# Transformer layer: windowed attention, dense FFN and top-1 routed experts

A Trainium2 kernel in Tile, and a series of changes to it. Each change is traced through the code, then its result is given.

Generators in `plans` emit the trace in slices: `build` always advances the one with the smallest time, and `need` makes it poll until keys are in `self.done`. `phase_a` normalizes x and stores q, k and v to DRAM; `smaxes` finds window maxima, and `units` computes the 129-key softmax and value products, with `norm` dividing into the `ah` and `al` tiles. `dense1` to `dense3` apply the output projection and the feed-forward network, while `route` sorts tokens into expert tiles of 256 rows and `moe` multiplies each tile by one expert's weights from `weD`. The matmuls of `mm3` are three F32R products of high and low halves. Tile generates the semaphores; slots of pool `q` and of three PSUM pools are shared by tag, and within a tag tiles are first written in trace order.

## The inputs

The reference program's inputs, by name, type and shape:

~~~text
L0_attn_x: float32 [8, 1024, 256]
L0_attn_Wq: float32 [256, 256]
L0_attn_bq: float32 [256]
L0_attn_Wk: float32 [256, 256]
L0_attn_bk: float32 [256]
L0_attn_Wv: float32 [256, 256]
L0_attn_bv: float32 [256]
L0_attn_Wo: float32 [256, 256]
L0_attn_bo: float32 [256]
L0_attn_g1: float32 [256]
L0_attn_b1: float32 [256]
L0_attn_W1: float32 [256, 1024]
L0_attn_c1: float32 [1024]
L0_attn_W2: float32 [1024, 256]
L0_attn_c2: float32 [256]
L0_attn_g2: float32 [256]
L0_attn_b2: float32 [256]
L0_ffn_gate_w: float32 [8, 256]
L0_ffn_expert_w: float32 [8, 256, 256]
~~~

## The kernel

This version passes the check below.

~~~python
from contextlib import ExitStack, nullcontext
import numpy as np
import concourse.bass as bass
import concourse.tile as tile
from concourse import mybir
from concourse.ap import dram_disjoint_views
from concourse.masks import make_identity
F32 = mybir.dt.float32
F32R = mybir.dt.float32r
F16 = mybir.dt.float16
BF16 = mybir.dt.bfloat16
I32 = mybir.dt.int32
AF = mybir.ActivationFunctionType
ALU = mybir.AluOpType
AX = mybir.AxisListType
PSUM = bass.MemoryType.PSUM
DRAM = bass.MemoryType.DRAM
P = 128
NB = 8
S = 1024
T = NB * S
D = 256
FFN = 1024
E = 8
G = 512
NG = T // G
TS, TSB = 256, 8
NS = (T + E * (TS - 1)) // TS
QS = 16.0
SS = 4.0 * QS * QS
EPS = 1e-5
TCARGS = dict(schedule_with_timeline_sim=True)
LAG, PTB = 3, 4
QN, QB, Q8B, MB, XSB, NNB = 12, 2, 1, 1, 2, 1
PO = [0.0] * 10
TL = 0.1
GO = 0.0
W1T = 0.0
X0, XA, MOA, GL = 1, "avav", 1, "v" * 8
ACC = dict(pst="st")
WEB = 1
DQ = ()
GC, GFB = "avavavav", 3
PS = dict(acc=4, st=2, z=2)
XNB = 2
TA, TAT, TD, PD = 0.096, 0.7, 1.344, 0.97
TSU, DSU, TZ, DZ = 0.1, 0.075, 0.8, 0.1
TW, DW = 2.0, 0.1
DSC, TM, DM = 0.0637, 3.632, 2.2
ND, DL = 5, 0.0976
class Net:
    def __init__(self, tc, a):
        self.tc, self.nc, self.a = tc, tc.nc, a
        self.uid = 0
    def name(self, s):
        self.uid += 1
        return f"{s}_{self.uid}"
    def dq(self, n):
        return self.nc.scalar if n in DQ else self.nc.sync
    def order(self, ins):
        return self.tc.issue_after(ins.ins) if ins is not None else nullcontext()
    def split(self, dst_h, dst_l, src, scale=None, eng=None):
        nc = self.nc
        if scale is None:
            nc.scalar.activation(dst_h, src, AF.Copy)
            (eng or nc.vector).tensor_tensor(dst_l, src, dst_h.bitcast(F32), ALU.subtract)
        else:
            nc.scalar.activation(dst_h, src, AF.Copy, scale=scale)
            nc.vector.scalar_tensor_tensor(dst_l, src, scale, dst_h.bitcast(F32), ALU.mult, ALU.subtract)
    def mm3(self, out, lh, ll, rh, rl, first, last):
        nc = self.nc
        for i, (x, y) in enumerate(((lh, rh), (lh, rl), (ll, rh))):
            nc.tensor.matmul(out, x, y, start=first and i == 0, stop=last and i == 2)
    def consts(self):
        nc, a, c = self.nc, self.a, self.c
        self.ident = c.tile([P, P], F32, name="ident", tag="ident")
        make_identity(nc, self.ident)
        self.mhalf = c.tile([P, 4], F32, name="mhalf", tag="mhalf")
        nc.gpsimd.memset(self.mhalf, -0.5)
        self.fill0 = nc.gpsimd.to_reg(0.0)
        qb = c.tile([P, 4], F32, name="qb", tag="qb")
        for i, n in enumerate(("bq", "bk")):
            nc.sync.dma_start(qb[:, 2 * i : 2 * i + 2], a[n].rearrange("(c p) -> p c", p=P), allow_slow_non_contiguous=True)
        self.qb = c.tile([P, 4], F32, name="qbs", tag="qbs")
        nc.vector.tensor_scalar(self.qb, qb, QS, None, ALU.mult)
    def stage(self, n, src):
        t = self.q.tile([P, *src.shape[1:]], F32, name=self.name(n), tag="ah", bufs=2)
        self.nc.sync.dma_start(t, src)
        return t
    def load_qkv(self):
        a = self.a
        w = self.q.tile([P, 2, 2, 512 + 264], F32R, name="wA", tag="gh", bufs=1)
        self.wqk = [w[:, i, :, :512] for i in range(2)]
        self.wvg = [w[:, i, :, 512:] for i in range(2)]
        for i, n in enumerate(("Wq", "Wk")):
            t = self.stage(n, a[n].rearrange("(c p) m -> p c m", p=P))
            self.split(*(x[:, :, 256 * i : 256 * i + 256] for x in self.wqk), t, QS)
        t = self.stage("Wv", a["Wv"].rearrange("(c p) m -> p c m", p=P))
        self.split(*(x[:, :, :256] for x in self.wvg), t)
        t = self.stage("gT", a["gateT"].rearrange("(c p) m -> p c m", p=P))
        self.split(*(x[:, :, 256:] for x in self.wvg), t)
        self.xhl = self.q.tile([P, 2, 2, 2, G], F32R, name="xhl", tag="gl", bufs=1)
        kc = self.q.tile([2, S], F16, name="kc", tag="al", bufs=2)
        self.nc.gpsimd.memset(kc, SS)
        self.nc.sync.dma_start(self.kcD, kc)
        self.done.add("kc")
        self.qhi = self.q.tile([P, 4, G], F16, name="qhi", tag="hh", bufs=1)
        self.qlo = self.q.tile([P, 4, G], F16, name="qlo", tag="hl", bufs=1)
    def pair(self, n, k, m):
        return [self.c.tile([P, k, m], F32R, name=n + x, tag=n + x) for x in "hl"]
    def setup(self):
        nc, a, c = self.nc, self.a, self.c
        def bc(n, ap):
            t = c.tile([P, D], F32, name=n, tag=n)
            nc.sync.dma_start(t, ap.unsqueeze(0).to_broadcast([P, D]))
            return t
        def col(n, ap, k):
            t = c.tile([P, k], F32, name=n, tag=n)
            nc.sync.dma_start(t, ap.rearrange("(c p) -> p c", p=P), allow_slow_non_contiguous=True)
            return t
        self.onesr = c.tile([2, P], F32R, name="onesr", tag="onesr")
        o1 = self.q.tile([2, P], F32, name="o1", tag="al", bufs=2)
        nc.gpsimd.memset(o1, 1.0)
        nc.vector.tensor_copy(self.onesr, o1)
        def biasrow(n, src):
            t = self.q.tile([1, 2, D], F32R, name=n, tag="al", bufs=2)
            self.split(t[:, 0, :], t[:, 1, :], src)
            d = self.dr.tile([2, D], F32, name=n + "D", tag=n + "D")
            nc.sync.dma_start(d.rearrange("a f -> (a f)").unsqueeze(0), t.rearrange("p a f -> p (a f)").bitcast(F32))
            r = c.tile([2, D], F32R, name=n + "r", tag=n + "r")
            nc.sync.dma_start(r.bitcast(F32), d)
            return r
        self.g1b, self.g2b, self.b2b = bc("g1b", a["g1"]), bc("g2b", a["g2"]), bc("b2b", a["b2"])
        self.hmasks()
        yield
        bvc = col("bvc", a["bv"], 2)
        wo = self.stage("Wo", a["Wo"].rearrange("(c p) m -> p c m", p=P))
        pb = self.acc("pbo")
        for cc in range(2):
            nc.tensor.matmul(pb[:1, :D], bvc[:, cc : cc + 1], wo[:, cc, :], start=cc == 0, stop=cc == 1)
        row = self.q.tile([1, 2, D], F32, name="row", tag="ah", bufs=2)
        nc.sync.dma_start(row[:, 0, :], a["bo"].unsqueeze(0))
        nc.vector.tensor_tensor(row[:, 0, :], pb[:1, :D], row[:, 0, :], ALU.add)
        self.bor = biasrow("bor", row[:, 0, :])
        row2 = self.q.tile([1, 2, D], F32, name="row2", tag="ah", bufs=2)
        nc.sync.dma_start(row2[:, 0, :], a["b1"].unsqueeze(0))
        nc.sync.dma_start(row2[:, 1, :], a["c2"].unsqueeze(0))
        nc.vector.tensor_tensor(row2[:, 0, :], row2[:, 0, :], row2[:, 1, :], ALU.add)
        self.b1c2 = biasrow("b1c2", row2[:, 0, :])
        yield
        t = self.q.tile([P, 2, D], F32, name="wop", tag="ah", bufs=2)
        src = a["Wo"].rearrange("(c p o r) m -> c o p r m", p=4, o=2, r=16)
        for o in range(2):
            for cc in range(2):
                nc.sync.dma_start(t[64 * o : 64 * o + 64, cc, :], src[cc, o])
        self.wo = self.pair("wo", 2, D)
        self.split(*self.wo, t, eng=nc.gpsimd)
        yield
        g1c, b1c, c1c = col("g1c", a["g1"], 2), col("b1c", a["b1"], 2), col("c1c", a["c1"], 8)
        self.w1 = self.pair("w1", 2, FFN)
        self.c1 = c.tile([P, 8], F32, name="c1x", tag="c1x")
        for cc in range(2):
            w1 = self.stage("W1", a["W1"][cc * P : cc * P + P])
            pc = self.acc("pc1")
            for f in range(8):
                nc.tensor.matmul(pc[:, f : f + 1], w1[:, f * P : f * P + P], b1c[:, cc : cc + 1], start=True, stop=True)
            nc.vector.tensor_tensor(self.c1, pc[:, :8], self.c1 if cc else c1c, ALU.add)
            nc.vector.tensor_scalar(w1, w1, g1c[:, cc : cc + 1], None, ALU.mult)
            self.split(*(x[:, cc, :] for x in self.w1), w1, eng=nc.gpsimd)
            yield
        self.w2 = self.pair("w2", 8, D)
        for k in range(2):
            w2 = self.stage("W2", a["W2"][k * G : k * G + G].rearrange("(c p) m -> p c m", p=P))
            self.split(*(x[:, 4 * k : 4 * k + 4, :] for x in self.w2), w2, eng=nc.gpsimd)
            yield
        self.done.add("w")
        self.routing_consts()
        self.done.add("rc")
        yield
    def experts(self):
        nc = self.nc
        for k in range(2 * E):
            t = self.q.tile([P, D], F32, name=self.name("wef"), tag="wef", bufs=WEB)
            nc.sync.dma_start(t, self.a["expT"][k * P : k * P + P, :])
            t2 = self.q.tile([P, 2, D], F32R, name=self.name("wes"), tag="wes", bufs=WEB)
            self.split(t2[:, 0], t2[:, 1], t, eng=nc.gpsimd)
            dst = self.weD[k // 2 * P : k // 2 * P + P].rearrange("p (a b f) -> p a b f", a=2, b=2)[:, :, k % 2, :]
            self.dq("wes").dma_start(dst, t2.bitcast(F32))
            yield
        self.done.add("we")
    def zero_fill(self):
        nc = self.nc
        z = self.c.tile([P, D], F32, name="z0", tag="z0")
        nc.gpsimd.memset(z, 0.0)
        self.zt = z
        n0 = T // P
        n = NS * TS // P - n0
        for k in range(0, n, 8):
            m = min(8, n - k)
            self.zrows(slice((n0 + k) * P, (n0 + k + m) * P), m)
            yield
        self.done.add("zero")
    def zrows(self, rows, m):
        src = self.zt[:, :D].unsqueeze(1).to_broadcast([P, m, D])
        self.nc.sync.dma_start(self.xs[rows, :].rearrange("(t p) f -> p t f", p=P), src)
    def routing_consts(self):
        nc, c, q = self.nc, self.c, self.q
        def t(n, sh, dt=F32):
            return q.tile(sh, dt, name=self.name(n), tag="ah", bufs=2)
        tr = t("tr", [P, 2, P])
        nc.gpsimd.memset(tr[:, 0, :], 1.0)
        nc.gpsimd.affine_select(tr[:, 1, :], tr[:, 0, :], pattern=[[1, P]], compare_op=ALU.is_gt, fill=0.0, base=0, channel_multiplier=-1)
        self.tri = c.tile([P, P], BF16, name="tri", tag="tri")
        nc.vector.tensor_copy(self.tri, tr[:, 1, :])
        self.ones = c.tile([P, P], BF16, name="ones", tag="ones")
        nc.vector.memset(self.ones, 1.0)
        self.rev = c.tile([P, E], F32, name="rev", tag="rev")
        nc.gpsimd.iota(self.rev, pattern=[[-1, E]], base=E, channel_multiplier=0, allow_small_or_imprecise_dtypes=True)
        self.sid = c.tile([1, NS], F32, name="sid", tag="sid")
        nc.gpsimd.iota(self.sid, pattern=[[1, NS]], base=0, channel_multiplier=0, allow_small_or_imprecise_dtypes=True)
    def hmasks(self):
        nc, c, q = self.nc, self.c, self.q
        t = q.tile([P, 4, 16], I32, name="hm", tag="ah", bufs=2)
        pi, p16, jj, h16 = (t[:, i, :] for i in range(4))
        nc.gpsimd.iota(pi, pattern=[[0, 16]], base=0, channel_multiplier=1)
        nc.gpsimd.iota(jj, pattern=[[1, 16]], base=0, channel_multiplier=0)
        nc.vector.tensor_scalar(p16, pi, 15, None, ALU.bitwise_and)
        self.mask = c.tile([P, 16], I32, name="mask", tag="mask")
        nc.vector.tensor_tensor(self.mask, jj, p16, ALU.is_lt)
        nc.vector.tensor_scalar(h16, pi, 4, None, ALU.arith_shift_right)
        hm = q.tile([P, 8], F16, name="hmf", tag="ah", bufs=2)
        nc.vector.tensor_tensor(hm, h16[:, :8], jj[:, :8], ALU.is_equal)
        self.done.add("hmask")
        self.hmask = c.tile([P, 8, 16], F16, name="hmask", tag="hmask")
        nc.vector.tensor_copy(self.hmask, hm.unsqueeze(2).to_broadcast([P, 8, 16]))
    def need(self, *keys):
        while not self.done.issuperset(keys):
            yield True
    def acc(self, n):
        k = ACC.get(n, "acc")
        return getattr(self, "p" + k).tile([P, 512], F32, name=self.name(n), tag=k)
    def stats(self, r, mv, rs, ve):
        nc, q = self.nc, self.q
        st = q.tile([P, 4, 6], F32, name=self.name("st"), tag="bst", bufs=2)
        for t in range(4):
            nc.vector.bn_stats(st[:, t, :], r[:, t, :])
            nc.vector.bn_aggr(mv[:, t, :], st[:, t, :])
        nc.vector.tensor_scalar(ve, mv[:, :, 1], EPS, None, ALU.add)
        nc.gpsimd.tensor_tensor(rs, ve, self.mhalf, ALU.pow)
    def lnt(self):
        q = self.q
        return (
            q.tile([P, 4, 2], F32, name=self.name("mv"), tag="mv", bufs=4),
            q.tile([P, 4], F32, name=self.name("rs"), tag="rs", bufs=4),
            q.tile([P, 4], F32, name=self.name("ve"), tag="ve", bufs=4),
        )
    def load_x(self, g):
        x = self.q.tile([P, 4, D], F32, name=self.name("x"), tag="r", bufs=2)
        self.nc.sync.dma_start(x, self.a["x"][g * G : g * G + G].rearrange("(t p) f -> p t f", p=P))
        return x
    def phase_a(self, g):
        nc, a, q = self.nc, self.a, self.q
        b, hf = g // 2, g % 2
        x = self.x0 if X0 and g == 0 else self.load_x(g)
        mv = self.mvA[:, 4 * g : 4 * g + 4, :]
        _, rs, ve = self.lnt()
        self.stats(x, mv, rs, ve)
        xn = q.tile([P, 4, D], F32, name=self.name("xn"), tag="xn", bufs=XNB)
        if "a" in XA:
            nm = q.tile([P, 4], F32, name=self.name("nma"), tag="nm", bufs=2)
            nc.vector.scalar_tensor_tensor(nm, mv[:, :, 0], -1.0, rs, ALU.mult, ALU.mult)
        for t in range(4):
            if XA[t] == "a":
                nc.scalar.activation(xn[:, t, :], x[:, t, :], AF.Identity, bias=nm[:, t : t + 1], scale=rs[:, t : t + 1])
            else:
                nc.vector.tensor_scalar(xn[:, t, :], x[:, t, :], mv[:, t, 0:1], rs[:, t : t + 1], ALU.subtract, ALU.mult)
        sd = self.sdA[:, 4 * g : 4 * g + 4]
        nc.vector.tensor_tensor(sd, ve, rs, ALU.mult)
        nc.vector.tensor_scalar(sd, sd, 1.0, None, ALU.add)
        self.dq("xn").dma_start(self.xnD[g], xn.rearrange("p t f -> p (t f)"))
        yield
        xh, xl = self.xhl[:, g % 2, 0], self.xhl[:, g % 2, 1]
        for cc in range(2):
            pt = self.acc("pt")
            for t in range(4):
                nc.tensor.transpose(pt[:, t * P : t * P + P], xn[:, t, cc * P : cc * P + P], self.ident)
            self.split(xh[:, cc, :], xl[:, cc, :], pt)
        yield
        for m in range(4):
            pq = self.acc("pq")
            for cc in range(2):
                sl = slice(m * P, m * P + P)
                self.mm3(pq, self.wqk[0][:, cc, sl], self.wqk[1][:, cc, sl], xh[:, cc, :], xl[:, cc, :], cc == 0, cc == 1)
            hi, lo = self.qhi[:, m, :], self.qlo[:, m, :]
            nc.scalar.activation(hi, pq, AF.Identity, bias=self.qb[:, m : m + 1])
            nc.vector.scalar_tensor_tensor(lo, pq, self.qb[:, m : m + 1], hi, ALU.add, ALU.subtract)
            dst = (self.qsD if m < 2 else self.ksD)[b][m % 2]
            for r, src in enumerate((hi, lo)):
                self.dq("qk").dma_start(dst[:, 16 * r : 16 * r + 16, hf * G : hf * G + G], src)
            yield
        for t2 in range(2):
            vs = q.tile([P, 4, 2, 6, 16], F32, name=self.name("vs"), tag="wt", bufs=2)
            for o in (1, 4):
                nc.gpsimd.memset(vs[:, :, :, o, :], 1.0)
            for t in range(2):
                k = 2 * t2 + t
                pv = self.pz.tile([P, 512], F32, name=self.name("pv"), tag="z")
                for cc in range(2):
                    tt = slice(k * P, k * P + P)
                    self.mm3(pv[:, :264], xh[:, cc, tt], xl[:, cc, tt], self.wvg[0][:, cc, :], self.wvg[1][:, cc, :], cc == 0, cc == 1)
                pr = pv[:, :256].rearrange("p (u c k r) -> p u c k r", u=4, c=2, k=2)
                vr = vs[:, :, t].rearrange("p u (c k) r -> p u c k r", c=2)[:, :, :, 0:3:2, :]
                for i in range(2):
                    nc.scalar.activation(vr[:, :, i], pr[:, :, i], AF.Copy)
                nc.vector.tensor_copy(self.sc[:, 4 * g + k, :], pv[:, 256:264])
            o = hf * 4 + 2 * t2
            self.dq("v").dma_start(self.vD[b][:, :, o : o + 2, :].rearrange("u p t k -> p u (t k)"), vs.rearrange("p u t k r -> p u (t k r)"))
            if t2 == 1:
                self.done.add(("a", g))
            yield
    def routing(self):
        nc, q = self.nc, self.q
        sc = self.sc
        self.rt = 0
        def t(n, sh, dt=F32):
            self.rt += 1
            return q.tile(sh, dt, name=self.name(n), tag=("wt", "wt", "ah", "ah", "al", "al")[self.rt % 6], bufs=2)
        gh = q.tile([P, 4096], F32, name="rtA", tag="gh", bufs=1)
        gl = q.tile([P, 4096], F32, name="rtB", tag="gl", bufs=1)
        off = [0, 0]
        def al(n, which=0):
            o = off[which]
            off[which] += n
            return (gh, gl)[which][:, o : o + n]
        mx = al(64)
        nc.vector.tensor_reduce(mx, sc, AX.X, ALU.max)
        eq = al(512).rearrange("p (j e) -> p j e", e=E)
        nc.vector.tensor_tensor(eq, sc, mx.unsqueeze(2).to_broadcast([P, 64, E]), ALU.is_equal)
        rv = self.rev.unsqueeze(1).to_broadcast([P, 64, E])
        nc.vector.tensor_tensor(eq, eq, rv, ALU.mult)
        nc.vector.tensor_reduce(mx, eq, AX.X, ALU.max)
        oh = al(512).rearrange("p (j e) -> p j e", e=E)
        nc.vector.tensor_tensor(oh, mx.unsqueeze(2).to_broadcast([P, 64, E]), rv, ALU.is_equal)
        ohb = self.ohb
        nc.vector.tensor_copy(ohb, oh.rearrange("p j e -> p (j e)"))
        p1 = self.acc("p1")
        nc.tensor.matmul(p1, self.tri, ohb, start=True, stop=True)
        p2 = self.acc("p2")
        nc.tensor.matmul(p2, self.ones, ohb, start=True, stop=True)
        cu = [al(65 * E, 1).rearrange("p (j e) -> p j e", e=E) for _ in range(2)]
        nc.vector.memset(cu[0][:, 0, :], 0.0)
        nc.vector.memset(cu[1][:, 0, :], 0.0)
        nc.vector.tensor_copy(cu[0][:, 1:, :], p2.rearrange("p (j e) -> p j e", e=E))
        i, d = 0, 1
        while d < 64:
            s_, o_ = cu[i], cu[1 - i]
            nc.vector.tensor_copy(o_[:, 1 : 1 + d, :], s_[:, 1 : 1 + d, :])
            nc.vector.tensor_tensor(o_[:, 1 + d :, :], s_[:, 1 + d :, :], s_[:, 1 : 65 - d, :], ALU.add)
            i, d = 1 - i, d * 2
        cum = cu[i]
        ni = self.ni
        nc.vector.tensor_scalar(ni, cum[:, 64, :], float(TS - 1), None, ALU.add)
        nc.vector.tensor_scalar(ni, ni, TSB, None, ALU.arith_shift_right)
        en = [al(E + 1, 1), al(E + 1, 1)]
        nc.vector.memset(en[0][:, 0:1], 0.0)
        nc.vector.memset(en[1][:, 0:1], 0.0)
        nc.vector.tensor_copy(en[0][:, 1:], ni)
        k, d = 0, 1
        while d < E:
            s_, o_ = en[k], en[1 - k]
            nc.vector.tensor_copy(o_[:, 1 : 1 + d], s_[:, 1 : 1 + d])
            nc.vector.tensor_tensor(o_[:, 1 + d :], s_[:, 1 + d :], s_[:, 1 : E + 1 - d], ALU.add)
            k, d = 1 - k, d * 2
        ends = en[k]
        base = al(E, 1)
        nc.vector.tensor_scalar(base, ends[:, :E], float(TS), None, ALU.mult)
        rk = al(512).rearrange("p (j e) -> p j e", e=E)
        nc.vector.tensor_tensor(rk, p1.rearrange("p (j e) -> p j e", e=E), cum[:, :64, :], ALU.add)
        nc.vector.tensor_tensor(rk, rk, base.unsqueeze(1).to_broadcast([P, 64, E]), ALU.add)
        nc.vector.tensor_tensor(rk, rk, oh, ALU.mult)
        sf = al(64)
        nc.vector.tensor_reduce(sf, rk, AX.X, ALU.add)
        nc.vector.tensor_copy(self.slot, sf)
        ge = al(NS * E, 1)[0:1].rearrange("p (s e) -> p s e", e=E)
        nc.vector.tensor_tensor(ge, self.sid.unsqueeze(2).to_broadcast([1, NS, E]), ends[0:1, 1:].unsqueeze(1).to_broadcast([1, NS, E]), ALU.is_ge)
        ef = al(NS, 1)[0:1]
        nc.vector.tensor_reduce(ef, ge, AX.X, ALU.add)
        nc.vector.tensor_scalar(ef, ef, float(E - 1), None, ALU.min)
        nc.vector.tensor_copy(self.eid, ef)
        lt = al(E, 1)[0:1]
        nc.vector.tensor_scalar(lt, ends[0:1, 1:], 1.0, 0.0, ALU.subtract, ALU.max)
        nc.vector.tensor_copy(self.last, lt)
        for e in range(E):
            r = nc.sync.value_load(self.last[0:1, e : e + 1], min_val=0, max_val=NS - 1)
            self.zrows(bass.ds(r * TS, TS), TS // P)
        self.done.add("free")
    def scatter(self, i):
        nc = self.nc
        xn = self.q.tile([P, 2, D], F32, name=self.name("xnr"), tag="xs", bufs=XSB)
        nc.sync.dma_start(xn.rearrange("p t f -> p (t f)"), self.xnD[i // 2][:, 512 * (i % 2) : 512 * (i % 2) + 512])
        for t in range(2):
            j = 2 * i + t
            nc.gpsimd.indirect_dma_start(self.xsv[j], bass.IndirectOffsetOnAxis(ap=self.slot[:, j : j + 1], axis=0), xn[:, t, :], None)
    def moe(self, s):
        nc, q = self.nc, self.q
        with self.order(self.wld[s - 2] if s > 1 else None):
            r = nc.sync.value_load(self.eid[0:1, s : s + 1], min_val=0, max_val=E - 1)
        wt = q.tile([P, 2, 2, D], F32R, name=self.name("wt"), tag="wt", bufs=2)
        self.wld.append(nc.sync.dma_start(wt.rearrange("p a b f -> p (a b f)").bitcast(F32), self.weD[bass.ds(r * P, P), :]))
        xs = q.tile([P, 2, D], F32, name=self.name("xs"), tag="xs", bufs=XSB)
        rows = slice(s * TS, s * TS + TS)
        nc.sync.dma_start(xs, self.xs[rows].rearrange("(t p) f -> p t f", p=P))
        pt = self.acc("pmt")
        for t in range(2):
            for cc in range(2):
                o = (2 * cc + t) * P
                nc.tensor.transpose(pt[:, o : o + P], xs[:, t, cc * P : cc * P + P], self.ident)
        xh = q.tile([P, 2, 2, P], F32R, name=self.name("mxh"), tag="mxh", bufs=MB)
        xl = q.tile([P, 2, 2, P], F32R, name=self.name("mxl"), tag="mxl", bufs=MB)
        self.split(xh.rearrange("p c t k -> p (c t k)"), xl.rearrange("p c t k -> p (c t k)"), pt)
        yield
        py = self.acc("py").rearrange("p (t f) -> p t f", t=2)
        for t in range(2):
            for cc in range(2):
                self.mm3(py[:, t, :], xh[:, cc, t, :], xl[:, cc, t, :], wt[:, 0, cc, :], wt[:, 1, cc, :], cc == 0, cc == 1)
        ys = q.tile([P, 2, D], F32, name=self.name("yso"), tag="yso", bufs=MB)
        nc.vector.tensor_tensor(ys, py, self.b2b.unsqueeze(1).to_broadcast([P, 2, D]), ALU.add)
        self.dq("ys").dma_start(self.ys[rows].rearrange("(t p) f -> p t f", p=P), ys)
        if s == NS - 1:
            self.done.add("moe")
        yield
    def smax_load(self, b, cc):
        nc, q = self.nc, self.q
        k8 = q.tile([P, S + 128], F16, name=self.name("k8"), tag="k8", bufs=2)
        nc.sync.dma_start(k8[:, 64 : 64 + S], self.ksD[b][cc][:, 0:16, :])
        nc.vector.tensor_copy(k8[:, 0:64], k8[:, 64:65].to_broadcast([P, 64]))
        nc.vector.tensor_copy(k8[:, 64 + S :], k8[:, 63 + S : 64 + S].to_broadcast([P, 64]))
        return k8
    def smax(self, b, cc, hf, k8):
        nc, q = self.nc, self.q
        q8 = q.tile([P, G], F16, name=self.name("q8"), tag="q8", bufs=Q8B)
        nc.sync.dma_start(q8, self.qsD[b][cc][:, 0:16, hf * G : hf * G + G])
        mx = q.tile([P, 32], F32, name=self.name("mx"), tag="mx", bufs=2)
        for i in range(0, 32, 3):
            n = min(3, 32 - i)
            if i % QN == 0:
                m = min(QN, 32 - i)
                qd = q.tile([P, QN, 8, 16], F16, name=self.name("qd"), tag="qd", bufs=QB)
                nc.vector.tensor_tensor(
                    qd[:, :m],
                    q8[:, 16 * i : 16 * i + 16 * m].rearrange("p (n u) -> p n u", u=16).unsqueeze(2).to_broadcast([P, m, 8, 16]),
                    self.hmask.unsqueeze(1).to_broadcast([P, m, 8, 16]),
                    ALU.mult,
                )
            pm = self.acc("pm")
            pr = pm[:, :432].rearrange("p (n k) -> p n k", k=144)
            for j in range(n):
                w0 = hf * G + 16 * (i + j)
                nc.tensor.matmul(pr[:, j, :], qd[:, i % QN + j].rearrange("p h u -> p (h u)"), k8[:, w0 : w0 + 144], start=True, stop=True)
            nc.vector.copy_predicated(pr[:, :n, 0:15], self.mask[:, :15].unsqueeze(1).to_broadcast([P, n, 15]), pr[:, :n, 129:144])
            nc.vector.tensor_reduce(mx[:, i : i + n], pr[:, :n, 0:129], AX.X, ALU.max)
            yield
        pt = self.acc("pmx")
        nc.tensor.transpose(pt[:32, :P], mx, self.ident)
        mo = q.tile([32, P], F16, name=self.name("mo"), tag="mo", bufs=2)
        if MOA:
            nc.scalar.activation(mo, pt[:32, :P], AF.Copy, scale=-1.0 / SS)
        else:
            nc.vector.tensor_scalar(mo, pt[:32, :P], -1.0 / SS, None, ALU.mult)
        self.dq("mo").dma_start(
            self.mD[b][cc][:, hf * G : hf * G + G].rearrange("h (n u) -> n h u", u=16),
            mo.rearrange("n (h u) -> n h u", u=16),
        )
        self.done.add(("m", b, cc, hf))
        yield
    def unit(self, b, u):
        nc, q = self.nc, self.q
        cc = u // 2
        st = {}
        for n, src in (("qs", self.qsD), ("ks", self.ksD)):
            t = q.tile([P, 2, S], F16, name=self.name(n), tag=n, bufs=2)
            hd = src[b][cc].rearrange("(v g j) r t -> v j r g t", v=2, j=2)
            md = self.mD[b][cc].rearrange("(v g j) t -> v j g t", v=2, j=2)
            for j in range(2):
                x = hd[u % 2, j]
                if n == "qs":
                    nc.sync.dma_start(t[64 * j : 64 * j + 32], x)
                    nc.sync.dma_start(t[64 * j + 32 : 64 * j + 48], x[:16])
                    nc.sync.dma_start(t[64 * j + 48 : 64 * j + 49], md[u % 2, j].unsqueeze(0))
                else:
                    nc.sync.dma_start(t[64 * j : 64 * j + 16], x[:16])
                    nc.sync.dma_start(t[64 * j + 16 : 64 * j + 48], x)
                    nc.sync.dma_start(t[64 * j + 48 : 64 * j + 49], self.kcD.unsqueeze(0))
            st[n] = t
        v = q.tile([P, 8, 96], F32, name=self.name("v"), tag="v", bufs=2)
        nc.sync.dma_start(v, self.vD[b][u])
        z = {}
        yield
        for t in range(8):
            w0, w1 = max(0, P * t - 64), min(S, P * t + 192)
            o0, o1 = w0 - (P * t - 64), w1 - (P * t - 64)
            psts = [self.acc("pst").rearrange("p (g c) -> p g c", g=2) for _ in range(2)]
            for g in range(2):
                for j in range(2):
                    r = slice(64 * j, 64 * j + 49)
                    nc.tensor.matmul(psts[j][:, g, o0:o1], st["ks"][r, g, t * P : t * P + P], st["qs"][r, g, w0:w1], start=True, stop=True)
            pt = q.tile([P, 2, 2, 256], F32, name=self.name("pt"), tag="pt", bufs=PTB)
            for j in range(2):
                with self.order(self.lgel):
                    self.lexp = nc.scalar.activation(pt[:, j, :, o0:o1], psts[j][:, :, o0:o1], AF.Exp, scale=1.0 / SS)
            p4 = pt.rearrange("p j g c -> p (j g) c")
            nc.gpsimd.affine_select(p4[:, :, o0:P], p4[:, :, o0:P], pattern=[[0, 4], [1, P - o0]], compare_op=ALU.is_ge, fill=self.fill0, base=o0, channel_multiplier=-1)
            nc.gpsimd.affine_select(p4[:, :, P:o1], p4[:, :, P:o1], pattern=[[0, 4], [-1, o1 - P]], compare_op=ALU.is_ge, fill=self.fill0, base=0, channel_multiplier=1)
            pts = pt
            self.pq.append((b, u, t, pts, v, z))
            if len(self.pq) > LAG:
                self.pv(*self.pq.pop(0))
            yield
    def flush(self):
        while self.pq:
            self.pv(*self.pq.pop(0))
    def pv(self, b, u, t, pts, v, z):
        nc, q = self.nc, self.q
        voff = (0, 16, 48, 64)
        w0, w1 = max(0, P * t - 64), min(S, P * t + 192)
        for hf in range(2):
            a0, a1 = max(w0, hf * G), min(w1, hf * G + G)
            if a0 >= a1:
                continue
            first = hf not in z
            if first:
                z[hf] = self.pz.tile([P, 512], F32, name=self.name("z"), tag="z")
            x0 = a0 - (P * t - 64)
            for h in range(4):
                nc.tensor.matmul(
                    z[hf][32 * h : 32 * h + 32, a0 - hf * G : a1 - hf * G],
                    v[:, t, voff[h] : voff[h] + 32],
                    pts[:, h % 2, h // 2, x0 : x0 + a1 - a0],
                    start=first,
                    stop=(t == 4 if hf == 0 else t == 7),
                    skip_group_check=True,
                )
        for hf, tl in ((0, 4), (1, 7)):
            if t == tl:
                zs = q.tile([P, G], F32, name=self.name("zs"), tag="zs", bufs=2)
                nc.scalar.activation(zs, z[hf], AF.Copy)
                self.dq("z").dma_start(self.zD[b][u // 2][hf][u % 2].rearrange("h r t -> (h r) t"), zs)
                if u % 2 == 1:
                    self.norm(b, u // 2, hf)
    def norm(self, b, cc, hf):
        nc, q = self.nc, self.q
        zr = self.zD[b][cc][hf].rearrange("v (k o) r t -> v k o r t", o=2).rearrange("v k o r t -> (v k) o r t")
        dc = q.tile([P, 32], F32, name=self.name("dc"), tag="dc", bufs=2)
        nn = q.tile([P, G], F32, name=self.name("nn"), tag="nn", bufs=NNB)
        for o in range(2):
            nc.sync.dma_start(dc[64 * o : 64 * o + 64], zr[:, o, 16 - 16 * o, :].rearrange("p (r t) -> p r t", r=16))
            nc.sync.dma_start(nn[64 * o : 64 * o + 64], zr[:, o, 16 * o : 16 * o + 16, :])
        rc = q.tile([P, 32], F32, name=self.name("rc"), tag="rc", bufs=2)
        nc.vector.reciprocal(rc, dc)
        self.dq("rc").dma_start(self.rD[b][cc][hf].rearrange("h (s t) -> (h s) t", s=16), rc)
        rb = q.tile([P, G], F32, name=self.name("rb"), tag="rb", bufs=NNB)
        nc.sync.dma_start(rb, self.rD[b][cc][hf].unsqueeze(1).to_broadcast([8, 16, G]))
        nc.vector.tensor_tensor(nn, nn, rb, ALU.mult)
        if cc == 0:
            self.ah[b, hf] = [q.tile([P, 2, G], F32R, name=self.name("a" + x), tag="a" + x, bufs=2) for x in "hl"]
        ah, al = self.ah[b, hf]
        nc.scalar.activation(ah[:, cc, :], nn, AF.Copy)
        nc.vector.tensor_tensor(al[:, cc, :], nn, ah[:, cc, :].bitcast(F32), ALU.subtract)
        if cc == 1:
            self.done.add(("n", 2 * b + hf))
    def dense1(self, g):
        nc, q = self.nc, self.q
        ah, al = self.ah.pop((g // 2, g % 2))
        xn = q.tile([P, 4, D], F32, name=self.name("xnd"), tag="xn", bufs=XNB)
        nc.sync.dma_start(xn.rearrange("p t f -> p (t f)"), self.xnD[g])
        hn = q.tile([P, 4, D], F32, name=self.name("hn"), tag="r", bufs=2)
        for t2 in range(2):
            pw = self.acc("pw").rearrange("p (t f) -> p t f", t=2)
            for t in range(2):
                tt = slice((2 * t2 + t) * P, (2 * t2 + t) * P + P)
                nc.tensor.matmul(pw[:, t, :], self.onesr, self.bor, start=True, stop=False)
                for cc in range(2):
                    self.mm3(pw[:, t, :], ah[:, cc, tt], al[:, cc, tt], self.wo[0][:, cc, :], self.wo[1][:, cc, :], False, cc == 1)
            nc.vector.tensor_tensor(hn[:, 2 * t2 : 2 * t2 + 2, :], pw, xn[:, 2 * t2 : 2 * t2 + 2, :], ALU.add)
            yield 0.06
        mv, rs, ve = self.lnt()
        self.stats(hn, mv, rs, ve)
        nm = q.tile([P, 4], F32, name=self.name("nm"), tag="nm", bufs=2)
        nc.vector.scalar_tensor_tensor(nm, mv[:, :, 0], -1.0, rs, ALU.mult, ALU.mult)
        for t in range(4):
            nc.scalar.activation(hn[:, t, :], hn[:, t, :], AF.Identity, bias=nm[:, t : t + 1], scale=rs[:, t : t + 1])
        for t in range(4):
            nc.scalar.activation(xn[:, t, :], xn[:, t, :], AF.Identity, bias=self.mvA[:, 4 * g + t, 0:1], scale=self.sdA[:, 4 * g + t : 4 * g + t + 1])
        self.den[g] = [xn, hn]
        yield 0.08
    def dense2(self, g):
        nc, q = self.nc, self.q
        xn, hn = self.den[g]
        hh = q.tile([P, 2, G], F32R, name=self.name("hh"), tag="hh", bufs=1)
        hl = q.tile([P, 2, G], F32R, name=self.name("hl"), tag="hl", bufs=1)
        for cc in range(2):
            pt = self.acc("pht")
            for t in range(4):
                nc.tensor.transpose(pt[:, t * P : t * P + P], hn[:, t, cc * P : cc * P + P], self.ident)
            self.split(hh[:, cc, :], hl[:, cc, :], pt)
            yield W1T
        nc.gpsimd.tensor_tensor(hn, hn, self.g1b.unsqueeze(1).to_broadcast([P, 4, D]), ALU.mult)
        gh = q.tile([P, 8, G], F32R, name=self.name("gh"), tag="gh", bufs=1)
        gl = q.tile([P, 8, G], F32R, name=self.name("gl"), tag="gl", bufs=1)
        for f in range(8):
            pf = self.acc("pf")
            fs = slice(f * P, f * P + P)
            for cc in range(2):
                self.mm3(pf, self.w1[0][:, cc, fs], self.w1[1][:, cc, fs], hh[:, cc, :], hl[:, cc, :], cc == 0, cc == 1)
            gf = q.tile([P, G], F32, name=self.name("gf"), tag="gf", bufs=GFB)
            with self.order(self.lexp):
                self.lgel = nc.scalar.activation(gf, pf, AF.Gelu_apprx_tanh, bias=self.c1[:, f : f + 1])
            if GC[f] == "a":
                nc.scalar.activation(gh[:, f, :], gf, AF.Copy)
            else:
                (nc.vector if GC[f] == "v" else nc.gpsimd).tensor_copy(gh[:, f, :], gf)
            (nc.vector if GL[f] == "v" else nc.gpsimd).tensor_tensor(gl[:, f, :], gf, gh[:, f, :].bitcast(F32), ALU.subtract)
        self.den[g] += [gh, gl]
        yield W1T
    def dense3(self, g):
        nc, q = self.nc, self.q
        xn, hn, gh, gl = self.den.pop(g)
        for t2 in range(2):
            pw = self.acc("pw2").rearrange("p (t f) -> p t f", t=2)
            for t in range(2):
                tt = slice((2 * t2 + t) * P, (2 * t2 + t) * P + P)
                nc.tensor.matmul(pw[:, t, :], self.onesr, self.b1c2, start=True, stop=False)
                for f in range(8):
                    self.mm3(pw[:, t, :], gh[:, f, tt], gl[:, f, tt], self.w2[0][:, f, :], self.w2[1][:, f, :], False, f == 7)
                    if f % 2 == 1:
                        yield 0.05
            nc.vector.tensor_tensor(hn[:, 2 * t2 : 2 * t2 + 2, :], pw, hn[:, 2 * t2 : 2 * t2 + 2, :], ALU.add)
        mv, rs, ve = self.lnt()
        self.stats(hn, mv, rs, ve)
        for t in range(4):
            nc.vector.scalar_tensor_tensor(hn[:, t, :], hn[:, t, :], mv[:, t, 0:1], self.g2b, ALU.subtract, ALU.mult)
            nc.vector.scalar_tensor_tensor(xn[:, t, :], hn[:, t, :], rs[:, t : t + 1], xn[:, t, :], ALU.mult, ALU.add)
        self.done.add(("d", g))
        if g < ND:
            self.dq("xo").dma_start(self.xnD[g], xn.rearrange("p t f -> p (t f)"))
        else:
            yield from self.need("moe")
            self.final(g, xn)
        yield 0.0
    def dense(self):
        for g in range(NG + 1):
            if g < NG:
                yield from self.need("w", "free", ("n", g))
                yield from self.dense1(g)
            if g > 0:
                yield from self.dense3(g - 1)
            if g < NG:
                yield from self.dense2(g)
    def final(self, g, o):
        nc = self.nc
        self.tc.cur_priority += int(GO * 100000)
        for t in range(4):
            j = 4 * g + t
            nc.gpsimd.indirect_dma_start(o[:, t, :], None, self.ys, bass.IndirectOffsetOnAxis(ap=self.slot[:, j : j + 1], axis=0), compute_op=ALU.add)
        self.dq("out").dma_start(self.a["out"][g * G : g * G + G].rearrange("(t p) f -> p t f", p=P), o)
    def late(self, g):
        o = self.q.tile([P, 4, D], F32, name=self.name("lt"), tag="wt", bufs=2)
        self.nc.sync.dma_start(o.rearrange("p t f -> p (t f)"), self.xnD[g])
        self.final(g, o)
        yield
    def build(self):
        tc, nc, a = self.tc, self.nc, self.a
        self.ah, self.wld = {}, []
        self.lexp = self.lgel = None
        self.pq = []
        self.den = {}
        self.done = set()
        with ExitStack() as es:
            self.dr = dr = es.enter_context(tc.tile_pool(name="dr", bufs=1, space=DRAM))
            def dt(n, sh, ty=F32):
                return dr.tile(sh, ty, name=n, tag=n)
            self.weD = dt("weD", [E * P, 1024])
            self.xs = dt("xsD", [NS * TS, D])
            self.xsv = dram_disjoint_views(self.xs, 4 * NG)
            self.ys = dt("ysD", [NS * TS, D])
            self.kcD = dt("kcD", [2, S], F16)
            self.xnD = [dt(f"xnD{g}", [P, 1024]) for g in range(NG)]
            self.qsD = [[dt(f"qsD{b}{c}", [8, 32, S], F16) for c in range(2)] for b in range(NB)]
            self.ksD = [[dt(f"ksD{b}{c}", [8, 32, S], F16) for c in range(2)] for b in range(NB)]
            self.mD = [[dt(f"mD{b}{c}", [8, S], F16) for c in range(2)] for b in range(NB)]
            self.vD = [dt(f"vD{b}", [4, P, 8, 96]) for b in range(NB)]
            self.zD = [[[dt(f"zD{b}{c}{h}", [2, 4, 32, G]) for h in range(2)] for c in range(2)] for b in range(NB)]
            self.rD = [[[dt(f"rD{b}{c}{h}", [8, G]) for h in range(2)] for c in range(2)] for b in range(NB)]
            self.c = c = es.enter_context(tc.tile_pool(name="const", bufs=1))
            self.sc = c.tile([P, 64, E], F32, name="sc", tag="sc")
            self.ohb = c.tile([P, 512], BF16, name="ohb", tag="ohb")
            self.ni = c.tile([P, E], I32, name="ni", tag="ni")
            self.slot = c.tile([P, 64], I32, name="slot", tag="slot")
            self.last = c.tile([1, E], I32, name="last", tag="last")
            self.eid = c.tile([1, NS], I32, name="eid", tag="eid")
            self.mvA = c.tile([P, 64, 2], F32, name="mvA", tag="mvA")
            self.sdA = c.tile([P, 64], F32, name="sdA", tag="sdA")
            self.q = es.enter_context(tc.tile_pool(name="q", bufs=1))
            for n, k in PS.items():
                setattr(self, "p" + n, es.enter_context(tc.tile_pool(name="p" + n, bufs=k, space=PSUM)))
            def smaxes():
                for b in range(NB):
                    yield from self.need("hmask", ("a", 2 * b + 1))
                    for cc in range(2):
                        k8 = self.smax_load(b, cc)
                        for hf in range(2):
                            yield from self.smax(b, cc, hf, k8)
            def units():
                for b in range(NB):
                    for u in range(4):
                        yield from self.need("kc", ("m", b, u // 2, 0), ("m", b, u // 2, 1))
                        yield from self.unit(b, u)
                self.flush()
                yield
            def seq(f, n, *keys):
                for i in range(n):
                    yield from self.need(*(k if isinstance(k, str) else (k[0], i) for k in keys))
                    yield from f(i)
            def route():
                yield from self.need("rc", "zero", ("a", NG - 1))
                self.routing()
                yield
                for i in range(2 * NG):
                    self.scatter(i)
                    yield
                self.done.add("scat")
            if X0:
                self.x0 = self.load_x(0)
            self.consts()
            self.load_qkv()
            rt = 16 * TA
            plans = [
                (seq(self.phase_a, NG), 0.0, TA / 8),
                (self.setup(), TSU, DSU),
                (self.zero_fill(), TZ, DZ),
                (self.experts(), TW, DW),
                (route(), rt, DSC),
                (smaxes(), TAT - 1.0, 1.0 / 48),
                (units(), TAT, 1.0 / 36),
                (seq(self.moe, NS, "scat", "we"), TM, DM / (2 * NS)),
                (self.dense(), TAT + TD, PD / 2),
                (seq(self.late, ND, "moe", ("d",)), TM + DM + TL, DL),
            ]
            pl = [[t0, i, g, d] for i, (g, t0, d) in enumerate(plans)]
            while pl:
                x = min(pl, key=lambda e: (e[0], e[1]))
                tc.cur_priority = 1000000 + int((x[0] + PO[x[1]]) * 100000)
                try:
                    y = next(x[2])
                    x[0] += 0.01 if y is True else x[3] if y is None else y * x[3]
                except StopIteration:
                    pl.remove(x)
_MAP = {
    "x": "x", "Wq": "Wq", "bq": "bq", "Wk": "Wk", "bk": "bk", "Wv": "Wv", "bv": "bv", "Wo": "Wo", "bo": "bo",
    "g1": "g1", "b1": "b1", "W1": "W1", "c1": "c1", "W2": "W2", "c2": "c2", "g2": "g2", "b2": "b2",
}
def kernel(**inputs):
    import concourse.bacc as _bacc
    from concourse.bass_utils import run_bass_kernel_spmd as _run
    v = {k: np.asarray(inputs["L0_attn_" + k]) for k in _MAP}
    v["x"] = v["x"].reshape(T, D)
    v["gateT"] = np.asarray(inputs["L0_ffn_gate_w"]).T
    v["expT"] = np.asarray(inputs["L0_ffn_expert_w"]).transpose(0, 2, 1).reshape(E * D, D)
    nc = _bacc.Bacc("TRN2", target_bir_lowering=False, num_devices=1)
    arrays, a = {}, {}
    for k, x in v.items():
        x = np.ascontiguousarray(x)
        arrays[f"in_{k}"] = x
        a[k] = nc.dram_tensor(f"in_{k}", x.shape, mybir.dt.from_np(x.dtype), kind="ExternalInput").ap()
    a["out"] = nc.dram_tensor("out_0", (T, D), F32, kind="ExternalOutput").ap()
    with tile.TileContext(nc, schedule_with_timeline_sim=True) as tc:
        Net(tc, a).build()
    r = _run(nc, [arrays], core_ids=[0])
    return r.results[0]["out_0"].reshape(NB, S, D)
~~~

## The check

Each version is built for the chip and then run in the instruction-level simulator with its race detector on. The run must end, and the outputs must be finite and agree with the reference within bounds. A version can fail by a data race (a PSUM bank conflict among them), a semaphore race, a deadlock, NaN or inf, wrong values, a read of memory that it has not written, or a refusal by the build. The simulator fills memory that was never written with NaN and refuses most reads of bytes that still belong to an earlier tile. Tile gives a tile its slot at its first write; tiles of one tag take their slots in the order in which the code first writes them, while other ready work may be reordered; a deadlock over slots is found when the kernel is built.

## Change 1, to the kernel above

~~~diff
--- before.py
+++ after.py
@@ -39,7 +39,6 @@
 X0, XA, MOA, GL = 1, "avav", 1, "v" * 8
 ACC = dict(pst="st")
 WEB = 1
-DQ = ()
 GC, GFB = "avavavav", 3
 PS = dict(acc=4, st=2, z=2)
 XNB = 2
@@ -55,8 +54,6 @@
     def name(self, s):
         self.uid += 1
         return f"{s}_{self.uid}"
-    def dq(self, n):
-        return self.nc.scalar if n in DQ else self.nc.sync
     def order(self, ins):
         return self.tc.issue_after(ins.ins) if ins is not None else nullcontext()
     def split(self, dst_h, dst_l, src, scale=None, eng=None):
@@ -100,10 +97,6 @@
         t = self.stage("gT", a["gateT"].rearrange("(c p) m -> p c m", p=P))
         self.split(*(x[:, :, 256:] for x in self.wvg), t)
         self.xhl = self.q.tile([P, 2, 2, 2, G], F32R, name="xhl", tag="gl", bufs=1)
-        kc = self.q.tile([2, S], F16, name="kc", tag="al", bufs=2)
-        self.nc.gpsimd.memset(kc, SS)
-        self.nc.sync.dma_start(self.kcD, kc)
-        self.done.add("kc")
         self.qhi = self.q.tile([P, 4, G], F16, name="qhi", tag="hh", bufs=1)
         self.qlo = self.q.tile([P, 4, G], F16, name="qlo", tag="hl", bufs=1)
     def pair(self, n, k, m):
@@ -185,13 +178,17 @@
             t2 = self.q.tile([P, 2, D], F32R, name=self.name("wes"), tag="wes", bufs=WEB)
             self.split(t2[:, 0], t2[:, 1], t, eng=nc.gpsimd)
             dst = self.weD[k // 2 * P : k // 2 * P + P].rearrange("p (a b f) -> p a b f", a=2, b=2)[:, :, k % 2, :]
-            self.dq("wes").dma_start(dst, t2.bitcast(F32))
+            nc.sync.dma_start(dst, t2.bitcast(F32))
             yield
         self.done.add("we")
     def zero_fill(self):
         nc = self.nc
         z = self.c.tile([P, D], F32, name="z0", tag="z0")
         nc.gpsimd.memset(z, 0.0)
+        kc = self.q.tile([2, S], F16, name="kc", tag="al", bufs=2)
+        nc.gpsimd.memset(kc, SS)
+        nc.sync.dma_start(self.kcD, kc)
+        self.done.add("kc")
         self.zt = z
         n0 = T // P
         n = NS * TS // P - n0
@@ -277,7 +274,7 @@
         sd = self.sdA[:, 4 * g : 4 * g + 4]
         nc.vector.tensor_tensor(sd, ve, rs, ALU.mult)
         nc.vector.tensor_scalar(sd, sd, 1.0, None, ALU.add)
-        self.dq("xn").dma_start(self.xnD[g], xn.rearrange("p t f -> p (t f)"))
+        nc.sync.dma_start(self.xnD[g], xn.rearrange("p t f -> p (t f)"))
         yield
         xh, xl = self.xhl[:, g % 2, 0], self.xhl[:, g % 2, 1]
         for cc in range(2):
@@ -296,7 +293,7 @@
             nc.vector.scalar_tensor_tensor(lo, pq, self.qb[:, m : m + 1], hi, ALU.add, ALU.subtract)
             dst = (self.qsD if m < 2 else self.ksD)[b][m % 2]
             for r, src in enumerate((hi, lo)):
-                self.dq("qk").dma_start(dst[:, 16 * r : 16 * r + 16, hf * G : hf * G + G], src)
+                nc.sync.dma_start(dst[:, 16 * r : 16 * r + 16, hf * G : hf * G + G], src)
             yield
         for t2 in range(2):
             vs = q.tile([P, 4, 2, 6, 16], F32, name=self.name("vs"), tag="wt", bufs=2)
@@ -314,7 +311,7 @@
                     nc.scalar.activation(vr[:, :, i], pr[:, :, i], AF.Copy)
                 nc.vector.tensor_copy(self.sc[:, 4 * g + k, :], pv[:, 256:264])
             o = hf * 4 + 2 * t2
-            self.dq("v").dma_start(self.vD[b][:, :, o : o + 2, :].rearrange("u p t k -> p u (t k)"), vs.rearrange("p u t k r -> p u (t k r)"))
+            nc.sync.dma_start(self.vD[b][:, :, o : o + 2, :].rearrange("u p t k -> p u (t k)"), vs.rearrange("p u t k r -> p u (t k r)"))
             if t2 == 1:
                 self.done.add(("a", g))
             yield
@@ -425,7 +422,7 @@
                 self.mm3(py[:, t, :], xh[:, cc, t, :], xl[:, cc, t, :], wt[:, 0, cc, :], wt[:, 1, cc, :], cc == 0, cc == 1)
         ys = q.tile([P, 2, D], F32, name=self.name("yso"), tag="yso", bufs=MB)
         nc.vector.tensor_tensor(ys, py, self.b2b.unsqueeze(1).to_broadcast([P, 2, D]), ALU.add)
-        self.dq("ys").dma_start(self.ys[rows].rearrange("(t p) f -> p t f", p=P), ys)
+        nc.sync.dma_start(self.ys[rows].rearrange("(t p) f -> p t f", p=P), ys)
         if s == NS - 1:
             self.done.add("moe")
         yield
@@ -467,7 +464,7 @@
             nc.scalar.activation(mo, pt[:32, :P], AF.Copy, scale=-1.0 / SS)
         else:
             nc.vector.tensor_scalar(mo, pt[:32, :P], -1.0 / SS, None, ALU.mult)
-        self.dq("mo").dma_start(
+        nc.sync.dma_start(
             self.mD[b][cc][:, hf * G : hf * G + G].rearrange("h (n u) -> n h u", u=16),
             mo.rearrange("n (h u) -> n h u", u=16),
         )
@@ -544,7 +541,7 @@
             if t == tl:
                 zs = q.tile([P, G], F32, name=self.name("zs"), tag="zs", bufs=2)
                 nc.scalar.activation(zs, z[hf], AF.Copy)
-                self.dq("z").dma_start(self.zD[b][u // 2][hf][u % 2].rearrange("h r t -> (h r) t"), zs)
+                nc.sync.dma_start(self.zD[b][u // 2][hf][u % 2].rearrange("h r t -> (h r) t"), zs)
                 if u % 2 == 1:
                     self.norm(b, u // 2, hf)
     def norm(self, b, cc, hf):
@@ -557,7 +554,7 @@
             nc.sync.dma_start(nn[64 * o : 64 * o + 64], zr[:, o, 16 * o : 16 * o + 16, :])
         rc = q.tile([P, 32], F32, name=self.name("rc"), tag="rc", bufs=2)
         nc.vector.reciprocal(rc, dc)
-        self.dq("rc").dma_start(self.rD[b][cc][hf].rearrange("h (s t) -> (h s) t", s=16), rc)
+        nc.sync.dma_start(self.rD[b][cc][hf].rearrange("h (s t) -> (h s) t", s=16), rc)
         rb = q.tile([P, G], F32, name=self.name("rb"), tag="rb", bufs=NNB)
         nc.sync.dma_start(rb, self.rD[b][cc][hf].unsqueeze(1).to_broadcast([8, 16, G]))
         nc.vector.tensor_tensor(nn, nn, rb, ALU.mult)
@@ -642,7 +639,7 @@
             nc.vector.scalar_tensor_tensor(xn[:, t, :], hn[:, t, :], rs[:, t : t + 1], xn[:, t, :], ALU.mult, ALU.add)
         self.done.add(("d", g))
         if g < ND:
-            self.dq("xo").dma_start(self.xnD[g], xn.rearrange("p t f -> p (t f)"))
+            nc.sync.dma_start(self.xnD[g], xn.rearrange("p t f -> p (t f)"))
         else:
             yield from self.need("moe")
             self.final(g, xn)
@@ -662,7 +659,7 @@
         for t in range(4):
             j = 4 * g + t
             nc.gpsimd.indirect_dma_start(o[:, t, :], None, self.ys, bass.IndirectOffsetOnAxis(ap=self.slot[:, j : j + 1], axis=0), compute_op=ALU.add)
-        self.dq("out").dma_start(self.a["out"][g * G : g * G + G].rearrange("(t p) f -> p t f", p=P), o)
+        nc.sync.dma_start(self.a["out"][g * G : g * G + G].rearrange("(t p) f -> p t f", p=P), o)
     def late(self, g):
         o = self.q.tile([P, 4, D], F32, name=self.name("lt"), tag="wt", bufs=2)
         self.nc.sync.dma_start(o.rearrange("p t f -> p (t f)"), self.xnD[g])
~~~

The change removes `dq` and `DQ` so that those DMAs are issued from `nc.sync` directly, and it moves the fill and store of `kc` from `load_qkv` to `zero_fill`. Two things are to be checked: whether every `unit` that reads `kcD` is traced after the store of `kc`, and whether `kc` at its new place in tag `al` gets a slot without a circular wait.

`units` runs `yield from self.need("kc", ("m", b, u // 2, 0), ("m", b, u // 2, 1))` before each `self.unit(b, u)`. `zero_fill` issues `nc.sync.dma_start(self.kcD, kc)` and then `self.done.add("kc")` in its first step, at `TZ` = 0.8. `units` begins at `TAT` = 0.7 and polls in steps of 0.01, so its first unit is traced after the store. The load of `kcD` into `ks` is then a tracked read after write, and it finds both rows filled with `SS` = 1024.

Tag `al` has two slots. Before `kc` it holds `o1` and the two `biasrow` tiles, which `setup` traces at 0.1 and 0.175. The copy into `onesr` releases the first and the two stores of the bias rows release the others; none of these reads `kc`. `kc` is read once, by its own store. The `al` tiles of `norm` are traced inside `units`, after `kc`, so they wait for it and it waits for none of them.

With `DQ = ()`, `dq` returned `nc.sync` at every call, so each queue is unchanged.

Verdict: it passes the check.

Result: the version passed the check.

## Change 2, on top of change 1

~~~diff
--- before.py
+++ after.py
@@ -38,7 +38,6 @@
 W1T = 0.0
 X0, XA, MOA, GL = 1, "avav", 1, "v" * 8
 ACC = dict(pst="st")
-WEB = 1
 GC, GFB = "avavavav", 3
 PS = dict(acc=4, st=2, z=2)
 XNB = 2
@@ -172,13 +171,11 @@
         yield
     def experts(self):
         nc = self.nc
-        for k in range(2 * E):
-            t = self.q.tile([P, D], F32, name=self.name("wef"), tag="wef", bufs=WEB)
-            nc.sync.dma_start(t, self.a["expT"][k * P : k * P + P, :])
-            t2 = self.q.tile([P, 2, D], F32R, name=self.name("wes"), tag="wes", bufs=WEB)
+        for e in range(E):
+            t = self.stage("We", self.a["expT"][e * D : e * D + D].rearrange("(c p) m -> p c m", p=P))
+            t2 = self.q.tile([P, 2, 2, D], F32R, name=self.name("wes"), tag="wt", bufs=2)
             self.split(t2[:, 0], t2[:, 1], t, eng=nc.gpsimd)
-            dst = self.weD[k // 2 * P : k // 2 * P + P].rearrange("p (a b f) -> p a b f", a=2, b=2)[:, :, k % 2, :]
-            nc.sync.dma_start(dst, t2.bitcast(F32))
+            nc.sync.dma_start(self.weD[e * P : e * P + P], t2.rearrange("p a b f -> p (a b f)").bitcast(F32))
             yield
         self.done.add("we")
     def zero_fill(self):
~~~

The change makes `experts` handle one whole expert per step, staging the weights in tag `ah` and the split halves in tag `wt`. Two things are to be checked: whether the `ah` slots that `experts` waits for are freed by `dense1` calls that do not themselves depend on `moe`, and whether each row of `weD` has the order of halves and chunks that `moe` reads.

Each `We` tile takes one of two `ah` slots; the `ah` tiles of `norm` hold theirs until `dense1` reads them. `units` starts at 0.8, once `kc` is done. A batch is 4 units of 9 steps of 1/36, so with `LAG` = 3 the `ah` tiles of batch 1 come near 2.27 and 2.38. The `We` tiles come at 2.0 to 2.7: three before these, one between, four after. The first four need `dense1(0)` and `dense1(1)`, traced at 2.04 and 2.14; the last four need `dense1(2)`, traced after `("n", 2)` near 2.77. `moe` starts after `TM` = 3.632, so its `py` follows those `pw` tiles in tag `acc`, and `dense3(0)` frees the `xn` slot of `dense1(2)`. None of them waits on `weD`.

`stage` puts weight row c·128+p at `t[p, c]`. `t2[:, 0]` holds the high halves and `t2[:, 1]` the low ones, flattened by `"p a b f -> p (a b f)"` into 1,024 columns. `moe` reads `wt[:, 0, cc, :]` and `wt[:, 1, cc, :]`, the same order. In tag `wt`, only `vs` tiles of `phase_a` come earlier, and their own stores free them.

Verdict: it passes the check.

Result: the version passed the check.

## Change 3, on top of change 2

~~~diff
--- before.py
+++ after.py
@@ -43,7 +43,7 @@
 XNB = 2
 TA, TAT, TD, PD = 0.096, 0.7, 1.344, 0.97
 TSU, DSU, TZ, DZ = 0.1, 0.075, 0.8, 0.1
-TW, DW = 2.0, 0.1
+TW, DW = 2.0, 0.2
 DSC, TM, DM = 0.0637, 3.632, 2.2
 ND, DL = 5, 0.0976
 class Net:
~~~

The change raises `DW` from 0.1 to 0.2, which spaces the steps of `experts` further apart in the trace order and in priority. Two things are to be checked: whether every `We` tile, at its new place among the `ah` tiles of `norm`, gets a slot without waiting on `moe`, and whether all stores to `weD` are traced before `moe` first reads it.

At `DW` = 0.2 the eight `We` tiles are traced at 2.0, 2.2 and so on to 3.4. `units` starts at 0.8, when `kc` enters `done`, and a batch is 4 units of 9 steps of 1/36. With `LAG` = 3, the `ah` tiles of batch 2 come near 3.27 (unit 1, `t` = 7) and 3.38 (unit 2, `t` = 2). The eighth `We` stands right behind them, and they fill both `ah` slots. `dense1(4)` and `dense1(5)` free those slots; `("n", 4)` is added near 3.77, so `dense1(4)` is traced after that.

`we` is added at 3.6 and `scat` at 1.536 + 33 × 0.0637 = 3.638. All stores to `weD` are thus traced before `moe(0)`, which starts at 3.64 and reaches `py` at 3.67, ahead of `dense1(4)`.

The circle closes. The eighth `We` waits for an `ah` slot; the slots wait for `dense1(4)` or `dense1(5)`; `pw` there comes after `py` in tag `acc`; `py` needs `wt`, whose load of a runtime row of `weD` needs all eight stores; the eighth store needs the eighth `We`.

Verdict: it deadlocks.

Result: the version deadlocked.

~~~text
DeadlockException: Deadlock detected!
Tile q8_1286_7545 (needed by I-7546, InstDMACopy from kernel.py::436) is waiting for a slot of tag 'q8' of pool 'q' (bufs=1); all of that tag's slots are held by q8_1160_6890.
Tile We_1091_6489 (needed by I-6490, InstDMACopy from kernel.py::84) is waiting for a slot of tag 'ah' of pool 'q' (bufs=2); all of that tag's slots are held by ah_1054_6298, ah_1088_6480.
Tile v_1326_7781 (needed by I-7782, InstDMACopy from kernel.py::490) is waiting for a slot of tag 'v' of pool 'q' (bufs=2); all of that tag's slots are held by v_1127_6698, v_1233_7271.
Tile k8_1575_9132 (needed by I-9133, InstDMACopy from kernel.py::429) is waiting for a slot of tag 'k8' of pool 'q' (bufs=2); all of that tag's slots are held by k8_1159_6886, k8_1366_8009.
[cut]
~~~

## Change 4, on top of change 2

~~~diff
--- before.py
+++ after.py
@@ -38,12 +38,13 @@
 W1T = 0.0
 X0, XA, MOA, GL = 1, "avav", 1, "v" * 8
 ACC = dict(pst="st")
+WEB = 1
 GC, GFB = "avavavav", 3
 PS = dict(acc=4, st=2, z=2)
 XNB = 2
 TA, TAT, TD, PD = 0.096, 0.7, 1.344, 0.97
 TSU, DSU, TZ, DZ = 0.1, 0.075, 0.8, 0.1
-TW, DW = 2.0, 0.1
+TW, DW = 2.0, 0.2
 DSC, TM, DM = 0.0637, 3.632, 2.2
 ND, DL = 5, 0.0976
 class Net:
~~~

The change defines the constant `WEB` as 1 and raises `DW` from 0.1 to 0.2, which spreads the steps of `experts` over a longer stretch of the trace. Two things are to be checked: whether the slot counts of the tiles in `experts` agree with the other users of tags `ah` and `wt`, and whether no `We` tile waits for an `ah` slot whose release depends on `moe`.

In `experts`, `stage` names `tag="ah", bufs=2` and the `wes` tile names `tag="wt", bufs=2`; neither uses `WEB`. `norm` also states two slots for `ah`, and `vs`, the `wt` of `moe` and `lt` state two for `wt`. The counts agree, and the constant changes no tile.

The eight steps of `experts` now run from 2.0 to 3.4, 0.2 apart. `units` is released by `kc` at 0.8 and spends 36 steps of 1/36 on a batch. In batch 2, `norm(2, 0, 0)` falls near 3.27 and `norm(2, 0, 1)` near 3.38, so both `ah` slots belong to attention when the last `We` asks at 3.4. Their readers are `dense1(4)`, traced after `("n", 4)` near 3.77, and the later `dense1(5)`.

`moe(0)` begins at 3.64, when `scat` is in, and traces `py` at 3.67. In tag `acc`, `py` must be written before the `pw` of `dense1(4)`. `py` needs `wt`, and in tag `wt` that tile follows the last `wes`, which is split from the last `We`. So `We` waits for `dense1(4)`, `dense1(4)` for `py`, and `py` for `We`: a deadlock at build.

Verdict: it deadlocks.

Result: the version deadlocked.

~~~text
DeadlockException: Deadlock detected!
Tile q8_1286_7545 (needed by I-7546, InstDMACopy from kernel.py::437) is waiting for a slot of tag 'q8' of pool 'q' (bufs=1); all of that tag's slots are held by q8_1160_6890.
Tile We_1091_6489 (needed by I-6490, InstDMACopy from kernel.py::85) is waiting for a slot of tag 'ah' of pool 'q' (bufs=2); all of that tag's slots are held by ah_1054_6298, ah_1088_6480.
Tile v_1326_7781 (needed by I-7782, InstDMACopy from kernel.py::491) is waiting for a slot of tag 'v' of pool 'q' (bufs=2); all of that tag's slots are held by v_1127_6698, v_1233_7271.
Tile k8_1575_9132 (needed by I-9133, InstDMACopy from kernel.py::430) is waiting for a slot of tag 'k8' of pool 'q' (bufs=2); all of that tag's slots are held by k8_1159_6886, k8_1366_8009.
[cut]
~~~
